# A change to a kernel

A Trainium2 kernel in raw Bass. Each change is traced through the code before it is run; then its result is given, and at the end why.

## The inputs

The reference program's inputs, by name, type and shape:

~~~text
x: float32 [64, 64, 256]
ctx_512: float32 [64, 64, 64]
L0_attn_Wq: float32 [256, 2048]
L0_attn_Wk: float32 [256, 2048]
L0_attn_Wv: float32 [256, 4096]
L0_attn_Wo: float32 [4096, 256]
L0_attn_Wa: float32 [256, 16]
L0_attn_Wb: float32 [256, 16]
L0_attn_qcw: float32 [2048, 4]
L0_attn_qcb: float32 [2048]
L0_attn_kcw: float32 [2048, 4]
L0_attn_kcb: float32 [2048]
L0_attn_vcw: float32 [4096, 4]
L0_attn_vcb: float32 [4096]
L0_ffn_w1: float32 [1024, 256]
L0_ffn_b1: float32 [1024]
L0_ffn_w2: float32 [256, 1024]
L0_ffn_b2: float32 [256]
~~~

## The kernel

This version passes the check below. Parts that the changes do not touch are left out, as marked.

~~~python
from contextlib import ExitStack
import numpy as np
import concourse.bass as bass
from concourse import mybir
ALU = mybir.AluOpType
ACT = mybir.ActivationFunctionType
F32 = mybir.dt.float32
F16 = mybir.dt.float16
AX_X = mybir.AxisListType.X
ds = bass.ds
P = 128
T = 64
E = 256
NB = 64
GT = 512
G = NB * T // GT
NP = GT // P
# ... lines 18 to 20 left out
F = 1024
# ... lines 22 to 50 left out
def build(nc, x, ctxT, ctxR, wall, wo, wab, cw, w1, b1, w2, b2, cst, out):
    ctx = ExitStack()
    with ctx:
        def sb(name, shape, dt=F32):
            return ctx.enter_context(nc.sbuf_tensor(name, shape, dt))
        def sem(name):
            return ctx.enter_context(nc.semaphore(name))
        WH = sb("WH", [P, 2, NH * 512], F16)
        WL = sb("WL", [P, 2, NH * 512], F16)
        WOS = sb("WOS", [P, 2, 2 * NH, E], F16)
# ... lines 61 to 64 left out
        ABH = sb("ABH", [P, 2, 32], F16)
        ABL = sb("ABL", [P, 2, 32], F16)
        W1 = sb("W1", [P, 2, F], F16)
        W2 = sb("W2", [P, FB, E], F16)
        B1 = sb("B1", [P, FB])
        B2 = sb("B2", [P, E])
        XP = sb("XP", [P, 2, NP, E])
        XN = sb("XN", [P, 2, NP, E])
        XB = sb("XB", [P, 2, 4, GT], F16)
        IDH = sb("IDH", [P, P], F16)
        MASKN = sb("MASKN", [P, 8, T], F16)
        XV = sb("XV", [P, 4, GT], F16)
        XK = sb("XK", [P, 4, GT], F16)
# ... lines 78 to 84 left out
        Y = sb("Y", [P, 4, GT])
        KQ = sb("KQ", [P, 2, 2, GT])
        SQ = sb("SQ", [P, GT])
        NEG = sb("NEG", [P, NP, BL])
        U0S = sb("U0S", [P, NP, T])
        M = sb("M", [P, 2, NP, T])
        KN = sb("KN", [P, 2, BL])
        BLN = sb("BLN", [P, BL])
        QL = sb("QL", [P, BL])
        KD = sb("KD", [P, BL])
        RI = sb("RI", [P, BL])
        KNL = sb("KNL", [P, BL])
        QNL = sb("QNL", [P, BL])
        ONES = sb("ONES", [P, BL])
        VB = sb("VB", [P, 64, 2, 9])
        MX = sb("MX", [P, 2, 8])
        SMALL = sb("SMALL", [P, 8])
        def dram(name, shape, dt=F32):
            return nc.dram_tensor(name, shape, dt).ap()
        NBAT = G * 2
        XHD = dram("XHD", [G, P, 4, GT], F16)
        EQD = dram("EQD", [G, P, NH, 256])
        BED = dram("BED", [P, G * 64])
        PGD = dram("PGD", [NBAT, P, 8, 512])
        QSD = dram("QSD", [NBAT, 8, NP, P])
        ED = dram("ED", [NBAT, P, BL * BL])
        KND = dram("KND", [NBAT, P, BL])
        QND = dram("QND", [NBAT, P, BL])
        X1D = dram("X1D", [G, P, NP, E])
        def scr(lo, n):
            return SCR[:, lo:lo + n]
        V = XN[:, 0].rearrange("p a e -> p (a e)").rearrange("p (b t) -> p b t", t=GT)
        VHL = XN[:, 0].rearrange("p a e -> p (a e)").bitcast(F16).rearrange("p (k b t) -> p k b t", k=2, t=GT)
        VW = XN[:, 1]
        ZG = XV[:, :, :].rearrange("p c t -> p (c t)").bitcast(F32).rearrange("p (n h) -> p n h", h=32)
        XKF = XK[:, :, :].rearrange("p c t -> p (c t)").bitcast(F32)
        LA = M[:, :, :, :].rearrange("p k a t -> p (k a t)").rearrange("p (n h) -> p n h", h=NH)
        BEA = XKF[:, 512:1024].rearrange("p (g h a) -> p g h a", g=G, a=NP)
        XVF = XV[:, :, :].rearrange("p c t -> p (c t)").bitcast(F32)
        WRAW = [KQ[:, :, :, :].rearrange("p s k t -> p (s k t)"), XP[:, :, :, :].rearrange("p s a e -> p (s a e)")]
        EQB = [XN[:, i].rearrange("p a e -> p (a e)").rearrange("p (h t) -> p h t", t=T) for i in range(2)]
        RHQ = [XB[:, i].rearrange("p c t -> p (c t)").bitcast(F32).rearrange("p (h t) -> p h t", t=T) for i in range(2)]
        TERN = Y[:, 0:2, :].rearrange("p b t -> p (b t)")
        GEX = Y[:, 0:2, :].rearrange("p k (n h) -> p k n h", h=NH)
        LTA = Y[:, 2, :].rearrange("p (n h) -> p n h", h=NH)
        LTM = Y[:, 3, :].rearrange("p (n h) -> p n h", h=NH)
        LP = scr(0, 1024).rearrange("p (j i) -> p j i", j=BL)
        LPD = scr(0, 1024 + BL + 1)[:, 0:BL * (BL + 1)].rearrange("p (j i) -> p j i", j=BL)[:, :, 0]
        LY = scr(1024, 1024).rearrange("p (j i) -> p j i", j=BL)
        LYD = scr(1024, 1024 + BL + 1)[:, 0:BL * (BL + 1)].rearrange("p (j i) -> p j i", j=BL)[:, :, 0]
        LT_ = scr(2048, 1024)
        PGK = [scr(3072 + 512 * i, 512) for i in range(2)]
        PGV = [scr(4096 + 512 * i, 512).rearrange("p (a k t) -> p a k t", a=NP, k=2) for i in range(2)]
        PGVF = [scr(4096 + 512 * i, 512) for i in range(2)]
        EN = [scr(5120 + 512 * i, 512).rearrange("p (l t) -> p l t", t=T) for i in range(2)]
        T1 = [scr(6144 + 512 * i, 512).rearrange("p (l t) -> p l t", t=T) for i in range(2)]
        EQM = [scr(7168 + 256 * i, 256) for i in range(2)]
        QS = [scr(7680 + 128 * i, 128) for i in range(2)]
        WHF, WLF = [w[:, :, :].rearrange("p c n -> p (c n)").bitcast(F32) for w in (WH, WL)]
        WOF = WOS[:, :, :, :].rearrange("p k n e -> p (k n e)").bitcast(F32)
        KG = [f.rearrange("p (c b g t) -> p c b g t", c=2, b=8, g=4) for f in (scr(0, 4096), WLF[:, 0:4096])]
        ES = [WLF[:, 4096 + 512 * n:4608 + 512 * n] for n in range(8)]
        PT = [WHF[:, 512 * n:512 * n + 512].rearrange("p (q s) -> p q s", q=4) for n in range(8)]
        HH = [WHF[:, 4096 + 1024 * n:5120 + 1024 * n].bitcast(F16).rearrange("p (f t) -> p f t", f=4) for n in range(2)]
        HL = [WHF[:, 6144 + 1024 * n:7168 + 1024 * n].bitcast(F16).rearrange("p (f t) -> p f t", f=4) for n in range(2)]
        H = [WOF[:, 2048 * n:2048 * n + 2048].rearrange("p (f t) -> p f t", f=4) for n in range(2)]
        XC = [WOF[:, 4096 + 1024 * n:5120 + 1024 * n].rearrange("p (a e) -> p a e", e=E) for n in range(3)]
        VBS = [VB, scr(4096, 1152).rearrange("p (n g d) -> p n g d", g=2, d=9)]
        VTS = [XVF[:, 512 * n:512 * n + 512].rearrange("p (b c) -> p b c", c=CD) for n in range(2)]
        QT = [KQ[:, n] for n in range(2)]
        RS = U0S[:, 0, 0:32]
        OB = M[:, 0].rearrange("p a t -> p (a t)").rearrange("p (n d) -> p n d", d=D8)
        ident = CST[:, C_ID:C_ID + 128]
        BANK = [ctx.enter_context(nc.psum_tensor(f"PS{i}", [P, GT], F32)) for i in range(8)]
        PJ = BANK[0:4]
        CH, VWB = BANK[4], BANK[5]
        AC = BANK[6:8]
        psN = CH[:, 0:128].rearrange("p (a t) -> p a t", a=NP)
        psU = CH[:, 128:384].rearrange("p (a t) -> p a t", a=NP)
        psQ = CH[:, 384:512]
        gram = CH[:, :].rearrange("p (a k t) -> p a k t", a=NP, k=2)
# ... lines 166 to 172 stand in the diff
            "pool": "rstd sq lane kg_zero vb_done rstd_a rstd_b hh_done b2_done",
            "act": """xh_done gate_s dec_exp tap0 tap1 tap2 tap3 silu0 silu1 silu2 silu3 vw_ev n_ev qs_ev qt_done xh2 exp_done pt_done gelu_done""",
            "dve": """ln_step xl_done z_done gate_v rhq_done conv0 conv1 conv2 conv3 m_done vl_done pg_done xa_done
                      ln_a ln_b xl2 mx_done sub_done rs_done ob_done nrm_done hl_done x3_done zero_e""",
            "pe": """tr_done gate_mm dec_mm proj0 proj1 proj2 proj3 vw_mm nu_mm qs_mm h_mm out_mm gr_mm
                     tr_a tr_b sc_mm pt_mm pv_mm f1_mm f2_mm""",
        }
        names += " ".join(owned.values()).split()
        S = {n: sem(n) for n in names}
        LW = [S[f"ld_w{n}"] for n in range(4)]
        def start_counts(eng, who):
            for n in owned[who].split():
                eng.sem_inc(S[n], 1)
        def at(count):
            return count + 1
        def heads(h, per=1, more=0):
            g, off = h
            return g * (NH * per) + (off * per + more + 1)
        def pairs(h, per=1, more=0):
            g, off = h
            return g * (8 * per) + ((off // 2) * per + more + 1)
        def quads(h, per=1, more=0):
            g, off = h
            return g * (4 * per) + ((off // 4) * per + more + 1)
        def batches(h, per=1, more=0):
            g, off = h
            return g * (2 * per) + ((off // 8) * per + more + 1)
        def groups(h, per=1, more=0):
            g, off = h
            return g * per + ((off // NH) * per + more + 1)
        def back(h, n=1):
            return (h[0], h[1] - n)
        def exists(h):
            return h is not None and (not isinstance(h[0], int) or 0 <= h[0] * NH + h[1] < NHEADS)
        def after(h, n):
            return not isinstance(h[0], int) or h[0] * NH + h[1] >= n
        DECB = [BANK[0:2], BANK[5:7]]
        UNITS = G * NP
        FIRST = NP
        AT_STEP = [1] * 8 + [2] * 10 + [0, 0]
        def units_of(v, k):
            if v is not None:
                return range(0)
            n0 = FIRST + sum(AT_STEP[:k[1]])
            return range(n0, n0 + AT_STEP[k[1]])
        def begins(v):
            return v is not None and isinstance(v[0], int) and v[0] * NH + v[1] == 0
        def schedule(eng, step):
            for k in range(NH + AHEAD):
                step(None, (0, k))
            for h in range(2):
                step((0, h), (0, h + NH + AHEAD))
            with eng.Fori(0, LOOPS) as g:
                for h in range(2, NH + 2):
                    step((g, h), (g, h + NH + AHEAD))
            for h in range(2, 2 * NH):
                step((LOOPS, h), (LOOPS, h + NH + AHEAD))
            step((G, 0), (G, NH + AHEAD))
        block = ctx.enter_context(nc.Block())
        @block.sync
        def _(sp):
            start_counts(sp, "sync")
            sp.dma_start(XP[:, 0], x[0]).then_inc(S["ld_x0"], 16)
            sp.dma_start(CST[:, :], cst).then_inc(S["ld_const"], 16)
            sp.dma_start(AB32[:, :, :], wab).then_inc(S["ld_const"], 16)
            sp.dma_start(CW[:, :, :], cw).then_inc(S["ld_const"], 16)
            sp.dma_start(B1[:, :], b1).then_inc(S["ld_const"], 16)
            sp.dma_start(B2[:, :], b2).then_inc(S["ld_const"], 16)
            sp.dma_start(XP[:, 1], x[1]).then_inc(S["ld_x1"], 16)
            for n in range(4):
                sp.dma_start(SCR[:, n * 2048:(n + 1) * 2048], wall[0][:, n * 2048:(n + 1) * 2048]).then_inc(LW[n], 16)
            for g in range(G):
                s = g % 2
                sp.wait_ge(S["xl_done"], at(2 * g + 2))
                sp.dma_start(XHD[g], XB[:, s, :, :]).then_inc(S[f"st_xh{s}"], 16)
                if g + 2 < G:
                    sp.wait_ge(S["ln_step"], at(13 * g + 13))
                    sp.dma_start(XP[:, s], x[g + 2]).then_inc(S[f"ld_x{s}"], 16)
                if g < 4:
                    sp.wait_ge(S["w_split"], g + 1)
                    sp.dma_start(SCR[:, g * 2048:(g + 1) * 2048], wall[1][:, g * 2048:(g + 1) * 2048]).then_inc(LW[g], 16)
                if g >= 4:
                    n = g - 4
                    sp.wait_ge(S["w_split"], n + 5)
                    sp.dma_start(SCR[:, n * 2048:(n + 1) * 2048], wo.rearrange("p n e -> p (n e)")[:, n * 2048:(n + 1) * 2048]).then_inc(LW[n], 16)
                if g == 4:
                    sp.dma_start(WRAW[0], w2).then_inc(S["ld_tern"], 16)
            sp.wait_ge(S["ln_step"], at(13 * G))
            sp.dma_start(WRAW[1], w1).then_inc(S["ld_tern"], 16)
# ... lines 262 to 385 left out
            def step(v, k):
# ... lines 387 to 392 left out
                if v is None and k[1] == 9:
                    sp.wait_ge(S["tern_done"], 7)
                    sp.dma_start(WRAW[1], w2).then_inc(S["ld_tern2"], 16)
# ... lines 396 to 408 left out
                if begins(v):
                    sp.wait_ge(S["tern_done"], 11)
# ... lines 411 to 453 left out
            def result(i):
                s = i % 3
                sp.wait_ge(S["x3_done"], at(2 * i + 2))
# ... lines 457 to 473 left out
            for s in range(3):
                sp.wait_ge(S[f"st_out{s}"], at(16 * ((G - s + 2) // 3)))
        @block.gpsimd
        def _(pool):
            start_counts(pool, "pool")
            nc.gpsimd.memset(MHALF[:, :], -0.5).then_inc(S["zeroed"], 1)
            pool.wait_ge(S["zeroed"], 1)
            nc.gpsimd.memset(ONES[:, :], 1.0).then_inc(S["zeroed"], 1)
            pool.wait_ge(S["zeroed"], 2)
            pool.wait_ge(S["ld_const"], 80)
            for g in range(G):
                pool.wait_ge(S["ln_step"], at(g * 13 + 9))
                nc.gpsimd.tensor_tensor(RSTD[:, 0], VE[:, 0], MHALF[:, 0:NP], ALU.pow).then_inc(S["rstd"], 1)
            pool.wait_ge(S["tern_sum"], 2)
            nc.gpsimd.partition_all_reduce(SMALL[:, 2:4], SMALL[:, 0:2], P, bass.bass_isa.ReduceOp.add).then_inc(S["tern_all"], 1)
            def lanes_begin(k):
                def done(n):
                    pool.wait_ge(S["lane"], batches(k, LANE_OPS, n))
                pool.wait_ge(S["ld_lp"], batches(k, 64, 64))
                pool.wait_ge(S["ld_bl"], batches(k, 64, 64))
                pool.nop(nofuse=True)
                nc.gpsimd.tensor_scalar(KD[:, :], LPD, 1e-24, None, ALU.max).then_inc(S["lane"], 1)
                pool.nop(nofuse=True)
                nc.gpsimd.memset(LY[:, :, :], 0.0).then_inc(S["lane"], 1)
                done(1)
                nc.gpsimd.tensor_tensor(RI[:, :], KD[:, :], MHALF[:, :], ALU.pow).then_inc(S["lane"], 1)
                done(2)
                pool.nop(nofuse=True)
                nc.gpsimd.memset(LYD, 1.0).then_inc(S["lane"], 1)
                done(3)
                nc.gpsimd.tensor_tensor(KNL[:, :], KD[:, :], RI[:, :], ALU.mult).then_inc(S["lane"], 1)
                done(5)
                nc.gpsimd.tensor_tensor(RI[:, :], RI[:, :], RI[:, :], ALU.mult).then_inc(S["lane"], 1)
                done(6)
                nc.gpsimd.tensor_tensor(RI[:, :], RI[:, :], BLN[:, :], ALU.mult).then_inc(S["lane"], 1)
                done(7)
                nc.gpsimd.tensor_tensor(LP, LP, RI[:, :][:, :, None].broadcast_to([P, BL, BL]), ALU.mult).then_inc(S["lane"], 1)
            def lanes_row(k, j):
                n, m = BL - 1 - j, j + 1
                t = LT_[:, 0:n * m].rearrange("p (i c) -> p i c", c=m)
                pool.wait_ge(S["lane"], batches(k, LANE_OPS, 8 + 2 * j))
                nc.gpsimd.tensor_tensor(t, LP[:, j, j + 1:BL][:, :, None].broadcast_to([P, n, m]),
                                        LY[:, j, 0:m][:, None, :].broadcast_to([P, n, m]), ALU.mult).then_inc(S["lane"], 1)
                pool.wait_ge(S["lane"], batches(k, LANE_OPS, 9 + 2 * j))
                nc.gpsimd.tensor_tensor(LY[:, j + 1:BL, 0:m], LY[:, j + 1:BL, 0:m], t, ALU.subtract).then_inc(S["lane"], 1)
            def lanes_end(k):
                pool.wait_ge(S["lane"], batches(k, LANE_OPS, LANE_OPS - 3))
                nc.gpsimd.tensor_tensor(LY, LY, RI[:, :][:, :, None].broadcast_to([P, BL, BL]), ALU.mult).then_inc(S["lane"], 1)
                pool.wait_ge(S["ld_ql"], batches(k, 16, 16))
                pool.nop(nofuse=True)
                nc.gpsimd.tensor_scalar(QL[:, :], QL[:, :], 1e-24, None, ALU.max).then_inc(S["lane"], 1)
                pool.wait_ge(S["lane"], batches(k, LANE_OPS, LANE_OPS - 1))
                nc.gpsimd.tensor_tensor(QNL[:, :], QL[:, :], MHALF[:, :], ALU.pow).then_inc(S["lane"], 1)
            def squares(k):
                pool.wait_ge(S["silu2"], heads(k, 1, 1))
                pool.wait_ge(S["qs_mm"], heads(k))
                nc.gpsimd.tensor_tensor(SQ[:, :], KQ[:, k[1] % 2, 1, :], KQ[:, k[1] % 2, 1, :], ALU.mult).then_inc(S["sq"], 1)
            def step(v, k):
                ph, kb = k[1] % 8, back(k, 8)
                if exists(kb):
                    if ph == 2:
                        lanes_begin(kb)
                    if ph >= 2:
                        for j in range(JCUT[ph - 2], JCUT[ph - 1]):
                            lanes_row(kb, j)
                    if ph == 7:
                        lanes_end(kb)
                if exists(back(k, 1)):
                    squares(back(k, 1))
            schedule(pool, step)
            for s in range(2):
                pool.wait_ge(S[f"st_pg{s}"], at(16 * (NHEADS // 2)))
            pool.wait_ge(S["st_le"], at(48 * 2 * G))
            nc.gpsimd.memset(scr(0, 4096), 0.0).then_inc(S["kg_zero"], 1)
            for b in range(4):
                pool.wait_ge(S[f"proj{b}"], at(NHEADS))
            pool.wait_ge(S["kg_zero"], at(1))
            nc.gpsimd.memset(WLF[:, 0:4096], 0.0).then_inc(S["kg_zero"], 1)
            pool.wait_ge(S["kg_zero"], at(2))
            pool.wait_ge(S["nu_mm"], at(NHEADS))
# ... lines 554 to 559 stand in the diff
                pool.wait_ge(S["zeroed"], 4 + 3 * n)
                nc.gpsimd.memset(v[64:128, :, 1, 8:9], 1.0).then_inc(S["zeroed"], 1)
                pool.wait_ge(S["zeroed"], 5 + 3 * n)
            def value_blocks(i):
                pool.wait_ge(S[f"ld_vt{i % 2}"], at(32 * (i // 2) + 32))
                if i >= 2:
                    pool.wait_ge(S["pv_mm"], at(4 * i - 4))
                for n in range(2):
                    pool.wait_ge(S["vb_done"], at(2 * i + n))
                    nc.gpsimd.tensor_copy(VBS[i % 2][64 * n:64 * n + 64, :, n, 0:8],
                                          VTS[i % 2][64 * n:64 * n + 64].rearrange("p b (k d) -> p (b k) d", d=D8)).then_inc(S["vb_done"], 1)
                pool.wait_ge(S["vb_done"], at(2 * i + 2))
            def rstd_rows(i):
                pool.wait_ge(S["ln_a"], at(13 * i + 9))
                nc.gpsimd.tensor_tensor(RSTD[:, 0], VE[:, 0], MHALF[:, 0:NP], ALU.pow).then_inc(S["rstd_a"], 1)
            def rstd_half(i, hf):
                cols = slice(2 * hf, 2 * hf + 2)
                pool.wait_ge(S["ln_b"], at(7 * (2 * i + hf) + 5))
                nc.gpsimd.tensor_tensor(RSTD[:, 1, cols], VE[:, 1, cols], MHALF[:, 0:2], ALU.pow).then_inc(S["rstd_b"], 1)
            def biased(i, hf):
                pool.wait_ge(S["ln_b"], at(7 * (2 * i + hf) + 7))
                xv = XC[i % 3][:, 2 * hf:2 * hf + 2, :]
                nc.gpsimd.tensor_tensor(xv, xv, B2[:, :][:, None, :].broadcast_to([P, 2, E]), ALU.add).then_inc(S["b2_done"], 1)
            def high_parts(i, hf):
                n = 2 * i + hf
                for f in range(4):
                    pool.wait_ge(S["gelu_done"], at(4 * n + f + 1))
                    pool.wait_ge(S["f2_mm"], at(max(n - 1, 0)))
                    nc.gpsimd.tensor_copy(HH[hf][:, f, :], H[hf][:, f, :]).then_inc(S["hh_done"], 1)
            rstd_rows(0)
            value_blocks(0)
            for i in range(G + 1):
                live, last, following = i < G, i > 0, i + 1 < G
                if last:
                    high_parts(i - 1, 0)
                    rstd_half(i - 1, 1)
                if following:
                    rstd_rows(i + 1)
                if last:
                    biased(i - 1, 1)
                    high_parts(i - 1, 1)
                if following:
                    value_blocks(i + 1)
                if live:
                    rstd_half(i, 0)
                    biased(i, 0)
        @block.scalar
        def _(act):
            start_counts(act, "act")
            A_ = nc.scalar
            def split(n):
                act.wait_ge(LW[n % 4], 16 * (n // 4 + 1))
                lo = (n % 4) * 2048
                dst = WH[:, n // 4, lo:lo + 2048] if n < 8 else WOS[:, 0].rearrange("p n e -> p (n e)")[:, lo:lo + 2048]
                A_.activation(dst, SCR[:, lo:lo + 2048], ACT.Copy, scale=WS).then_inc(S["w_hi"], 1)
            for g in range(G):
                s = g % 2
                if g >= 2:
                    act.wait_ge(S[f"st_xh{s}"], at(16 * (g // 2)))
                    act.wait_ge(S["gate_mm"], at(g - 1))
                for c in range(2):
                    act.wait_ge(S["tr_done"], at(2 * g + c + 1))
                    A_.activation(XB[:, s, c, :], PJ[2 * s + c][:, :], ACT.Copy).then_inc(S["xh_done"], 1)
                split(g)
            for n in range(8, 12):
                split(n)
            act.wait_ge(S["z_done"], at(G))
            act.wait_ge(S["gate_v"], at(2))
            A_.activation(GEX[:, 0], LTA, ACT.Exp, scale=-1.0).then_inc(S["gate_s"], 1)
            A_.activation(GEX[:, 1], ZG[:, :, 16:32], ACT.Exp, scale=-1.0).then_inc(S["gate_s"], 1)
            act.wait_ge(S["gate_v"], at(3))
            A_.activation(LTA, GEX[:, 0], ACT.Ln).then_inc(S["gate_s"], 1)
            def exponents(n):
                s = n % 2
                act.wait_ge(S["dec_mm"], at(n + 1))
                if n >= 2:
                    act.wait_ge(S[f"st_eq{s}"], at(16 * (n // 2)))
                for i in range(2):
                    ins = A_.activation(EQB[s][:, 8 * i:8 * i + 8, :], DECB[s][i][:, :].rearrange("p (h t) -> p h t", h=8), ACT.Exp)
                ins.then_inc(S["dec_exp"], 1)
# ... lines 640 to 661 left out
            def values(w, half):
# ... lines 663 to 667 left out
                for i in range(2):
                    a = 2 * half + i
                    l = 4 * (off % 8) + a
                    ins = A_.activation(VW[:, a, :], VWB[:, E * i:E * i + E], ACT.Copy, scale=KN[:, kn, l:l + 1])
# ... lines 672 to 682 left out
            def step(v, k):
                w, kp, kq = (None if v is None else back(v)), back(k), back(k, 2)
                if begins(v):
                    for s in range(2):
                        act.wait_ge(S[f"st_eq{s}"], at(8 * UNITS))
                    act.wait_ge(S["tern_done"], 11)
# ... lines 689 to 749 left out
            for i in range(G + 1):
                live, last, following = i < G, i > 0, i + 1 < G
                for u in range(8):
                    if live:
# ... lines 754 to 761 left out
                    if u == 6 and live:
                        ffn_rows(i, 0)
        @block.vector
        def _(dve):
            start_counts(dve, "dve")
            V_ = nc.vector
            dve.wait_ge(S["ld_const"], 80)
            V_.tensor_copy(ABH[:, :, :], AB32[:, :, :]).then_inc(S["conv_scaled"], 1)
            cwv = CW[:, :, :].rearrange("p h (b n) -> p (h b) n", n=5)[:, :, 0:4]
            V_.tensor_scalar(cwv, cwv, 1.0 / WS, None, ALU.mult).then_inc(S["conv_scaled"], 1)
            dve.wait_ge(S["conv_scaled"], 2)
            V_.tensor_tensor(ABL[:, :, :], AB32[:, :, :], ABH[:, :, :], ALU.subtract).then_inc(S["conv_scaled"], 1)
            V_.tensor_copy(IDH[:, :], ident).then_inc(S["conv_scaled"], 1)
            V_.tensor_scalar(MASKN[:, :, :], CST[:, C_MQ:C_MQ + 64][:, None, :].broadcast_to([P, 8, T]), 500.0, -500.0,
                             ALU.mult, ALU.add).then_inc(S["conv_scaled"], 1)
# ... lines 777 to 795 left out
            def gates_in(g):
                dve.wait_ge(S["gate_mm"], at(g + 1))
                V_.tensor_copy(ZG[:, NP * g:NP * g + NP, :], BANK[4 + g % 2][:, 0:128].rearrange("p (a n) -> p a n", a=NP)).then_inc(S["z_done"], 1)
            def split(n):
                dve.wait_ge(S["w_hi"], n + 1)
                sl = slice((n % 4) * 2048, (n % 4 + 1) * 2048)
                hi, lo = (WH[:, n // 4, sl], WL[:, n // 4, sl]) if n < 8 else [WOS[:, k].rearrange("p n e -> p (n e)")[:, sl] for k in range(2)]
                V_.scalar_tensor_tensor(lo, SCR[:, sl], WS, hi, ALU.mult, ALU.subtract).then_inc(S["w_split"], 1)
            for g in range(G):
# ... lines 805 to 816 left out
                if g:
                    split(g - 1)
# ... lines 819 to 825 left out
            for n in range(7, 12):
                split(n)
# ... lines 828 to 846 left out
            dve.wait_ge(S["ld_tern"], 32)
            for n in range(2):
                V_.tensor_reduce(SMALL[:, n:n + 1], WRAW[1 - n], AX_X, ALU.add, apply_absolute_value=True).then_inc(S["tern_sum"], 1)
            def ternary_scales():
                dve.wait_ge(S["tern_all"], 1)
                V_.tensor_scalar(SMALL[:, 4:6], SMALL[:, 2:4], 1.0 / (E * F), 1e-8, ALU.mult, ALU.max).then_inc(S["tern_done"], 1)
                dve.wait_ge(S["tern_done"], 1)
                V_.tensor_scalar(SMALL[:, 6:8], SMALL[:, 4:6], -0.5, None, ALU.mult).then_inc(S["tern_done"], 1)
                dve.wait_ge(S["tern_done"], 2)
                V_.tensor_scalar(SMALL[:, 0:2], SMALL[:, 4:6], 0.5, None, ALU.mult).then_inc(S["tern_done"], 1)
            def ternary(n, half):
                dst = (W1[:, :, :].rearrange("p c f -> p (c f)"), W2[:, :, :].rearrange("p f e -> p (f e)"))[n]
                cols = slice(1024 * half, 1024 * half + 1024)
                m = 3 + 4 * n + 2 * half
                if n:
                    dve.wait_ge(S["ld_tern2"], 16)
                dve.wait_ge(S["tern_done"], m)
                V_.tensor_scalar(TERN, WRAW[1][:, cols], SMALL[:, 6 + n:7 + n], None, ALU.is_lt).then_inc(S["tern_done"], 1)
                dve.wait_ge(S["tern_done"], m + 1)
                V_.scalar_tensor_tensor(dst[:, cols], WRAW[1][:, cols], SMALL[:, n:n + 1], TERN, ALU.is_gt, ALU.subtract).then_inc(S["tern_done"], 1)
# ... lines 867 to 976 left out
            def attended(i, p):
                n = 4 * i + p
                pv = PVB[:, 0:288].rearrange("p (n d) -> p n d", d=9)
# ... lines 980 to 984 left out
                V_.tensor_tensor(OB[:, :, :], pv[:, :, 0:8], RS[:, :][:, :, None].broadcast_to([P, 32, D8]), ALU.mult).then_inc(S["ob_done"], 1)
# ... lines 986 to 1000 left out
            def results(i, hf):
# ... lines 1002 to 1005 left out
                V_.tensor_tensor(xv, F2B[:, :].rearrange("p (a e) -> p a e", a=2), xv, ALU.add).then_inc(S["x3_done"], 1)
            arrived(0)
            normalized(0)
            for i in range(G + 2):
                live, last, following = i < G, 0 < i <= G, i + 1 < G
                for u in range(8):
                    if live:
# ... lines 1013 to 1015 left out
                    if u == 7 and live:
                        low_rows(i, 0)
                    if live:
# ... lines 1019 to 1027 left out
                    if u in (3, 5, 7) and live:
# ... lines 1029 to 1035 left out
                    if u == 5 and live:
                        moments(i, 0)
                    if u == 6 and live:
# ... lines 1039 to 1042 left out
        def _(pe):
            start_counts(pe, "pe")
            mm = nc.tensor.matmul
            pe.wait_ge(S["ld_const"], 80)
            pe.wait_ge(S["conv_scaled"], 5)
# ... lines 1048 to 1056 left out
            def gates(g):
# ... lines 1058 to 1061 left out
                for p in range(NP):
                    k = 0
                    for c in range(2):
                        for xi, wt in ((c, ABH), (2 + c, ABH), (c, ABL)):
                            ins = mm(BANK[4 + s][:, 32 * p:32 * p + 32], XB[:, s, xi, P * p:P * p + P], wt[:, c, :],
# ... lines 1067 to 1074 left out
            def decays(n):
# ... lines 1076 to 1078 left out
                for i in range(2):
                    mm(DECB[n % 2][i][:, :], CST[:, C_LE:C_LE + 128], RHQ[n % 2][:, 8 * i:8 * i + 8, :].rearrange("p a t -> p (a t)"),
                       start=True, stop=False)
                    ins = mm(DECB[n % 2][i][:, :], IDH[:, :], MASKN[:, :, :].rearrange("p h t -> p (h t)"), start=False, stop=True)
# ... lines 1083 to 1085 left out
            pe.wait_ge(S["w_split"], 12)
            pe.wait_ge(S["zeroed"], 2)
            def project(h, b, xb, loaded):
# ... lines 1089 to 1092 left out
                for c in range(2):
                    for wt, xi in ((WH, c), (WH, 2 + c), (WL, c)):
                        ins = mm(PJ[b][:, :], wt[:, c, w0:w0 + P], xb[:, xi, :], start=(n == 0), stop=(n == 5))
                        n += 1
                ins.then_inc(S[f"proj{b}"], 1)
            def values(w, half):
# ... lines 1099 to 1101 left out
                for i in range(2):
                    a = 2 * half + i
                    t = 0
                    for n in range(2):
                        for vk, wk in ((0, 0), (0, 1), (1, 0)):
                            ins = mm(VWB[:, E * i:E * i + E], VHL[:, vk, n, P * a:P * a + P], WOS[:, wk, 2 * (w[1] % NH) + n, :],
# ... lines 1108 to 1115 left out
            def off_diagonal(v):
# ... lines 1117 to 1120 left out
                for a in range(NP):
                    for n in range(2):
                        r = 64 * n
                        ins = mm(psN[r + 32:r + 64, a, :], PGV[s][r:r + 32, a, 0, 32:64], EN[u][r:r + 32, l0 + a, 0:32],
                                 start=True, stop=True, tile_position=(r, r + 32))
            def query_sums(k):
                pe.wait_ge(S["sq"], heads(k, 1, 1))
                pe.nop(nofuse=True)
                for a in range(NP):
                    ins = mm(psQ[32 * a:32 * a + 32, :], ONES[:, :], SQ[:, P * a:P * a + P], start=True, stop=True, tile_position=(0, 32 * a))
                ins.then_inc(S["qs_mm"], 1)
            def diagonal(v):
                u, s, l0 = (v[1] // 2) % 2, v[1] % 2, 4 * (v[1] % 2)
                for a in range(NP):
                    for n in range(2):
                        b = slice(64 * n, 64 * n + 64)
                        ins = mm(psU[b, a, :], EN[u][b, l0 + a, :], PGV[s][b, a, 1, :], start=(a == 0), stop=False,
                                 tile_position=(64 * n, 64 * n), skip_group_check=True)
                ins.then_inc(S["nu_mm"], 1)
            def correction(v, k):
# ... lines 1141 to 1144 left out
                for a in range(NP):
                    for n in range(2):
                        lo, hi = 64 * n, 64 * n + 32
                        ins = mm(psU[lo:lo + 32, a, :], NEG[hi:hi + 32, a, :], U0S[hi:hi + 32, a, :], start=False, stop=True,
                                 tile_position=(hi, lo), skip_group_check=True)
                ins.then_inc(S["h_mm"], 1)
            def outputs(w):
# ... lines 1152 to 1157 left out
                for a in range(NP):
                    for n in range(2):
                        b = slice(64 * n, 64 * n + 64)
                        ins = mm(AC[a // 2][b, E * (a % 2):E * (a % 2) + E], M[b, off % 2, a, :], VW[b, a, :],
                                 start=(off % NH == 0 and a % 2 == 0), stop=(off % NH == NH - 1), tile_position=(64 * n, 64 * n), skip_group_check=True)
                ins.then_inc(S["out_mm"], 1)
            def grams(v, k):
# ... lines 1165 to 1172 left out
                for a in range(NP):
                    for n in range(2):
                        c0 = P * a + 64 * n
                        ins = mm(gram[64 * n:64 * n + 64, a], KQ[:, s, 0, c0:c0 + 64], KQ[:, s, :, c0:c0 + 64], start=True, stop=True)
# ... lines 1177 to 1217 left out
            pe.wait_ge(S["tern_done"], 11)
            pe.wait_ge(S["vw_ev"], at(2 * NHEADS))
            def rows_transposed(i):
                pe.wait_ge(S["ln_a"], at(13 * i + 13))
                for c in range(2):
                    for p in range(NP):
                        ins = nc.tensor.transpose(TRB[c][:, P * p:P * p + P], XN[:, 0, p, P * c:P * c + P], ident)
                    ins.then_inc(S["tr_a"], 1)
            def half_transposed(i, hf):
                pe.wait_ge(S["ln_b"], at(7 * (2 * i + hf) + 7))
                for c in range(2):
                    for a in range(2):
                        ins = nc.tensor.transpose(TRB[1][:, HT * c + P * a:HT * c + P * a + P], XN[:, 1, 2 * hf + a, P * c:P * c + P], ident)
                ins.then_inc(S["tr_b"], 1)
            def scores(i, u):
                p, h = u // 2, u % 2
                pe.wait_ge(S["sub_done"], at(max(16 * i + 2 * u - 2, 0)))
                if u == 0:
                    pe.wait_ge(S["qt_done"], at(2 * i + 2))
                    pe.wait_ge(S[f"ld_kg{i % 2}"], at(512 * (i // 2) + 512))
                for c in range(2):
                    for n in range(2):
                        b = 2 * p + n
                        for j in range(2):
                            r = 2 * h + j
                            ins = mm(SCB[h][j][64 * n:64 * n + 64, 256 * c:256 * c + 256], QT[i % 2][32 * r:32 * r + 32, c, T * b:T * b + T],
                                     KG[i % 2][32 * r:32 * r + 32, c, b].rearrange("p g t -> p (g t)"), start=True, stop=True, tile_position=(32 * r, 64 * n))
                ins.then_inc(S["sc_mm"], 1)
            def transposes_of(i, u):
                if u in (1, 5) and i:
                    pe.wait_ge(S["gelu_done"], at(4 * (2 * i - 2 + u // 4) + 4))
                if u == 6 and i + 1 < G:
                    pe.wait_ge(S["qt_done"], at(2 * i + 4))
                for j in range(2):
                    n = 16 * i + 2 * u + j
                    pe.wait_ge(S["exp_done"], at(n + 1))
                    if n >= 2:
                        pe.wait_ge(S["pt_done"], at(n - 1))
                    if j == 1 and u == 3 and i:
                        pe.wait_ge(S["xl2"], at(2 * i))
                    if j == 1 and u == 7:
                        pe.wait_ge(S["xl2"], at(2 * i + 1))
                    for q in range(4):
                        ins = nc.tensor.transpose(TRB[j][:, P * q:P * q + P], ES[n % 8][:, P * q:P * q + P], ident)
                    ins.then_inc(S["pt_mm"], 1)
            def weighted(i, p):
                n = 4 * i + p
                pe.wait_ge(S["pt_done"], at(4 * n + 4))
                pe.wait_ge(S["ob_done"], at(n))
                if p == 0:
                    pe.wait_ge(S["vb_done"], at(2 * i + 2))
                for r in range(4):
                    for q in range(4):
                        kv = 4 * (q // 2) + r
                        for b2 in range(2):
                            col = (2 * kv + q % 2) * 18
                            ins = mm(PVB[64 * b2:64 * b2 + 64, col:col + 18], PT[(4 * n + r) % 8][:, q, 64 * b2:64 * b2 + 64],
                                     VBS[i % 2][:, 8 * (2 * p + b2) + kv].rearrange("p g d -> p (g d)"), start=True, stop=True)
                ins.then_inc(S["pv_mm"], 1)
            def hidden(i, hf):
                n = 2 * i + hf
                pe.wait_ge(S["xl2"], at(n + 1))
                for f in range(4):
                    if f >= 2:
                        pe.wait_ge(S["gelu_done"], at(4 * n + f - 1))
                    for e in range(2):
                        k = 0
                        for c in range(2):
                            for xi in (c, 2 + c):
                                ins = mm(TRB[f % 2][:, HT * e:HT * e + HT], W1[:, c, P * (2 * f + e):P * (2 * f + e) + P], XB[:, hf, xi, 0:HT],
                                         start=(k == 0), stop=(k == 3))
                                k += 1
                    ins.then_inc(S["f1_mm"], 1)
            def summed(i, hf, fs):
                n = 2 * i + hf
                for f in fs:
                    pe.wait_ge(S["hl_done"], at(4 * n + f // 2 + 1))
                    if f == 0:
                        pe.wait_ge(S["x3_done"], at(n))
                    for a in range(2):
                        for k, ht in enumerate((HH, HL)):
                            c0 = HT * (f % 2) + P * a
                            ins = mm(F2B[:, E * a:E * a + E], ht[hf][:, f // 2, c0:c0 + P], W2[:, f, :],
# ... lines 1301 to 1320 stand in the diff
                        if live:
                            pe.wait_ge(S["pt_done"], at(16 * i + 2 * u + 2))
                        hidden(i - 1, u // 4)
                    if u == 2 and last:
                        summed(i - 1, 0, range(0, 4))
                        if live:
                            pe.wait_ge(S["pt_done"], at(16 * i + 6))
                        else:
                            pe.wait_ge(S["gelu_done"], at(8 * i - 4))
                        half_transposed(i - 1, 1)
                    if u == 3 and last:
                        summed(i - 1, 0, range(4, 8))
                    if u == 5 and following:
                        pe.wait_ge(S["pt_done"], at(16 * i + 12))
                        rows_transposed(i + 1)
                    if u == 6 and last:
                        summed(i - 1, 1, range(0, 4))
                    if u == 6 and live:
                        pe.wait_ge(S["pt_done"], at(16 * i + 14))
                        half_transposed(i, 0)
                    if u == 7 and last:
                        summed(i - 1, 1, range(4, 8))
_NAMES = ["x", "ctxT", "ctxR", "wall", "wo", "wab", "cw", "w1", "b1", "w2", "b2", "cst"]
def kernel(**inp):
    import numpy as _np
    import concourse.bacc as _bacc
    from concourse import mybir as _mybir
    from concourse.bass_utils import run_bass_kernel_spmd as _run
    a = {k: _np.asarray(v) for k, v in inp.items()}
    x = a["x"].reshape(G, NP, P, E).transpose(0, 2, 1, 3)
    c = a["ctx_512"]
    ctxT = c.reshape(G, 8 * T, CD).transpose(0, 2, 1)
    ctxR = c.reshape(G, 8, T, CD).transpose(0, 2, 1, 3)
    wq = a["L0_attn_Wq"].reshape(E, NH, DK)
    wk = a["L0_attn_Wk"].reshape(E, NH, DK)
    wv = a["L0_attn_Wv"].reshape(E, NH, 2 * DK)
    wall = _np.concatenate([wq, wk, wv], axis=2).reshape(2, P, NH * 512)
    wo = a["L0_attn_Wo"].reshape(2 * NH, P, E).transpose(1, 0, 2)
    wab = _np.concatenate([a["L0_attn_Wa"], a["L0_attn_Wb"]], axis=1).reshape(2, P, 32).transpose(1, 0, 2)
    def taps(w, b, n):
        return _np.concatenate([w, b[:, None]], axis=1).reshape(NH, n, P, 5)
    cw = _np.concatenate([taps(a["L0_attn_qcw"], a["L0_attn_qcb"], 1), taps(a["L0_attn_kcw"], a["L0_attn_kcb"], 1),
                          taps(a["L0_attn_vcw"], a["L0_attn_vcb"], 2)], axis=1).transpose(2, 0, 1, 3).reshape(P, NH, 20)
    w1 = a["L0_ffn_w1"].T.reshape(2, P, F).transpose(1, 0, 2).reshape(P, 2 * F)
    w2 = a["L0_ffn_w2"].T.reshape(FB, P, E).transpose(1, 0, 2).reshape(P, FB * E)
    b1 = a["L0_ffn_b1"].reshape(FB, P).T
    b2 = _np.broadcast_to(a["L0_ffn_b2"][None, :], (P, E))
    vals = dict(x=x, ctxT=ctxT, ctxR=ctxR, wall=wall, wo=wo, wab=wab, cw=cw, w1=w1, b1=b1, w2=w2, b2=b2, cst=constants())
    nc = _bacc.Bacc("TRN2", target_bir_lowering=False, num_devices=1)
    arrays, args = {}, []
    for name in _NAMES:
        v = _np.ascontiguousarray(vals[name])
        arrays[f"in_{name}"] = v
        args.append(nc.dram_tensor(f"in_{name}", v.shape, _mybir.dt.from_np(v.dtype), kind="ExternalInput").ap())
    out = nc.dram_tensor("out", (G, P, NP, E), _mybir.dt.float32, kind="ExternalOutput").ap()
    build(nc, *args, out)
    r = _run(nc, [arrays], core_ids=[0])
    y = r.results[0]["out"]
    return y.transpose(0, 2, 1, 3).reshape(NB, T, E)
~~~

## The check

Each version is built for the chip and then run in the instruction-level simulator with its race detector on. The run must end, and the outputs must be finite and agree with the reference within bounds. A version can fail by a data race, a semaphore race, a deadlock, NaN or inf, wrong values, a read of memory that it has not written, or a refusal by the build. The simulator fills memory that was never written with NaN and refuses most reads of bytes that still belong to an earlier tile. The race detector takes semaphore waits and drains, with what follows from them, as order. Queue order serves between TensorE's matmuls and transposes, except in the row-tile case below; on another engine it does not order a compute instruction's write after an earlier compute instruction's read, whatever the distance. It also counts as data races, when nothing orders them, two engines on one PSUM bank and 32-partition quadrant, reads included; two matmuls from different row tiles of one tiling mode into one bank and quadrant; and two Pool instructions in which different Q7 cores both read or both write the same 16 partitions, the cores being counted from each operand's start partition. A wait on an engine's compute instruction covers its earlier compute instructions. Most reads of SBUF or PSUM bytes last written under another tensor's name are refused, padding included.

## Change 1, to the kernel above

~~~diff
--- before.py
+++ after.py
@@ -166,7 +166,7 @@
         SCB, TRB = [BANK[0:2], BANK[2:4]], BANK[4:6]
         PVB, F2B = BANK[6], BANK[7]
         HT = GT // 2
-        names = "ld_const ld_w0 ld_w1 ld_w2 ld_w3 ld_tern ld_tern2 w_split w_hi tern_sum tern_all tern_done zeroed conv_scaled".split()
+        names = "ld_const ld_w0 ld_w1 ld_w2 ld_w3 ld_tern ld_tern2 w_split w_hi tern_sum tern_all tern_done zeroed conv_scaled idle_zero".split()
         owned = {
             "sync": """ld_x0 ld_x1 st_xh0 st_xh1 st_eq0 st_eq1 st_be ld_xv ld_xk ld_eq0 ld_eq1 ld_pv0 ld_pv1 ld_en0 ld_en1 ld_t0 ld_t1
                        ld_kn0 ld_kn1 st_pg0 st_pg1 st_qs0 st_qs1 ld_lp ld_bl ld_ql st_le ld_xa st_x1 ld_y0 ld_y1 ld_y2 ld_kg0 ld_kg1 ld_vt0 ld_vt1 st_out0 st_out1 st_out2""",
@@ -554,6 +554,8 @@
             pool.wait_ge(S["m_done"], at(NHEADS))
             for n in range(2):
                 v = VBS[n]
+                if n == 0:
+                    nc.gpsimd.memset(SQ[:, :], 0.0).then_inc(S["idle_zero"], 1)
                 nc.gpsimd.memset(v[:, :, :, :], 0.0).then_inc(S["zeroed"], 1)
                 pool.wait_ge(S["zeroed"], 3 + 3 * n)
                 nc.gpsimd.memset(v[0:64, :, 0, 8:9], 1.0).then_inc(S["zeroed"], 1)
@@ -1301,20 +1303,36 @@
                                      start=(f == 0 and k == 0 and a == 0), stop=(f == FB - 1 and k == 1), skip_group_check=True)
                 if fs[-1] == FB - 1:
                     ins.then_inc(S["f2_mm"], 1)
+            idle = SQ[:, 0:P].bitcast(F16)
+            def keep_busy(n, bank=F2B):
+                for _ in range(n):
+                    mm(bank[:, 0:E], IDH[:, :], idle, start=False, stop=True, skip_group_check=True)
+            pe.wait_ge(S["idle_zero"], 1)
+            keep_busy(130, BANK[2])
             rows_transposed(0)
+            keep_busy(6, BANK[2])
             scores(0, 0)
             scores(0, 1)
             for i in range(G + 1):
                 live, last, following = i < G, i > 0, i + 1 < G
                 for u in range(8):
+                    fill = live and u not in (0, 4)
+                    if fill and u in (1, 5) and i:
+                        pe.wait_ge(S["x3_done"], at(2 * i - 2 + u // 4))
+                    if fill:
+                        keep_busy(5)
                     if u == 0 and last:
                         weighted(i - 1, 3)
                     if u in (2, 4, 6) and live:
                         weighted(i, u // 2 - 1)
+                    if fill:
+                        keep_busy(10 if u in (3, 7) else 4)
                     if u < 6 and live:
                         scores(i, u + 2)
                     if u >= 6 and following:
                         scores(i + 1, u - 6)
+                    if fill:
+                        keep_busy(12 if u in (1, 5) else 4)
                     if live:
                         transposes_of(i, u)
                     if u in (0, 4) and last:
~~~

### Trace

1. Hunks in order.
 - `names` gains `idle_zero`, owned by no start-count list.
 - Pool: under `n == 0`, `memset(SQ[:, :], 0.0)` increments `idle_zero` by 1, before the memset of `VB`.
 - PE: `idle = SQ[:, 0:P].bitcast(F16)`. `keep_busy` issues matmuls of `IDH` by `idle` into columns 0:256 of a bank, with `start=False`, `stop=True`; the default bank is `F2B`, which is `BANK[7]`.
 - PE: a wait on `idle_zero`, then 130 fillers into `BANK[2]` before `rows_transposed(0)` and 6 after it.
 - PE loop: `fill` when `live` and `u` is not 0 or 4. There is a wait on `x3_done` at u = 1 and 5 for i > 0, then three filler batches per u into bank 7.

2. Operands. `SQ[:, 0:P]` is 128 fp32, so the bitcast gives 256 fp16 elements, equal to E = 256. `IDH` is [128,128] fp16, and the output is [128,256] fp32, which is 1 KiB inside one 2 KiB bank. Contraction is over 128 partitions on both sides. The operands are legal.

3. Who writes `idle` before the first read? Pool's memset covers all 128 × 512 fp32 of `SQ` under the name SQ, and `pe.wait_ge(S["idle_zero"], 1)` stands before the first filler. The semaphore gets no start count and one increment, so the threshold 1 is met by that memset alone. `IDH` is written by DVE before `conv_scaled` reaches 5, on which PE waits at its start. No printed line writes either tensor later. Lines of the DVE tail are left out; nothing printed there names `SQ`.

4. Does the memset overrun a reader of `SQ`? The reader is `query_sums`, whose matmuls read `SQ[:, P * a:P * a + P]`. Pool has passed `pool.wait_ge(S["nu_mm"], at(NHEADS))`, the diagonal of the last head. `schedule` runs k ahead of v, so the last `query_sums` precedes that diagonal on PE, and the wait covers it. The last `squares` write is covered too, since `query_sums` waits on `sq`.

5. Pool neighbours. The earlier WLF memset is waited for through `kg_zero` at(2). The SQ memset and the full VB memset both begin at partition 0, so each core keeps its own 16 partitions. The next memsets `v[0:64...]` and `v[64:128...]` follow waits on `zeroed` 3 and 4, which cover earlier Pool instructions. The `zeroed` counts 3, 4, 5 and 6, 7, 8 are unchanged, as the new memset increments another name.

6. Can `idle_zero` hang? Its Pool predecessors wait on `proj`, `nu_mm` and `m_done` at their final counts, and on stores. The PE work among them precedes the new wait in program order. No printed Pool wait before the memset needs a tail matmul.

7. Fillers into `BANK[2]`: could an engine still be reading it? It is `PJ[2]`, evacuated in the head loop. Pool's `m_done` at(NHEADS) precedes `idle_zero`, so the DVE work of the last heads up to there is covered; the convolution of head k comes steps before the M of the same head. PE also waits `vw_ev` at(2 * NHEADS), the last ACT evacuation, which comes after that head's taps. The next users of bank 2 are `scores(0, 1)` with `start=True`, behind the fillers on the same queue. The fillers use the whole array and the scores use 32-row tiles, so they are not different row tiles of one tiling mode. Old values are finite, a zero is added, and the scores overwrite.

8. Fillers into bank 7 at i = 0. This bank was `AC[1]`. Is its last evacuation ordered? The first filler there is at u = 1, after `rows_transposed(0)`, which waits `ln_a` at 13. That is a DVE count from `normalized(0)`, and DVE's evacuation (`xa_done` is DVE's) comes earlier on its queue, so the wait covers it. The evacuation's own lines are left out. Columns 0:256 were written by `outputs` for a = 2 on both 64-partition halves, so nothing is unwritten.

9. Does a filler disturb the sum in `F2B`? `summed` has `start` only at f = 0, k = 0, a = 0. The Trainium skill's PSUM page says that such a matmul clears the bits of the whole bank, and that a matmul without it adds where the bit is set. The first matmul sets the bits of columns 0:256. Column 256 onward is overwritten by a = 1 in the same call, and fillers never touch it. Fillers between `range(0, 4)` at u = 2 and `range(4, 8)` at u = 3 therefore add zero to columns 0:256. `stop=True` in mid-group has no effect on the bits by the same page, and `skip_group_check=True` is given.

10. Bank 7 against the DVE read in `results`. Take i = 1. `summed(0, 0, range(4, 8))` ends u = 3, after that trip's fillers. u = 4 has none. At u = 5 the wait is at(2·1 − 2 + 1) = at(1), the first result. `summed(0, 1, range(4, 8))` ends u = 7. At i = 2, u = 0 has none, and u = 1 waits at(2), the second result. For a middle i the counts are 2i − 2 and 2i − 1, matching `summed`'s own `x3_done` at(n) for n = 2i − 2 and 2i − 1. At i = 1, u = 1 the threshold at(0) is met by the start count. At i = G no filler runs. Every read of the bank stands between a finished sum and a wait.

11. Do the moved waits close a cycle? The same counts were awaited before by `summed` at u = 2 and u = 6, so PE now blocks a little earlier. At u = 1, PE has issued `scores(i, 2)`, `weighted(i - 1, 3)`, `transposes_of(i, 0)` and `hidden(i - 1, 0)`; the awaited sum was issued at u = 7 of the previous trip. At u = 5, PE has issued `scores(i, 6)`, `weighted(i, 1)` and `hidden(i - 1, 1)`; the awaited sum was issued at u = 3. A hang needs DVE to place `results` behind work on `scores(i, 3)` or `scores(i, 7)`, or behind `weighted(i, 2)`. The DVE lines that place it are left out. Nothing printed shows such a place: `low_rows(i, 0)` at DVE u = 7 aligns DVE's trips with PE's, so DVE has several units of scores to run on.

12. Weighing. Zero data, covered columns and the two `x3_done` waits leave no visible fault. The riskiest new access is the bank 7 filler against DVE's read of `F2B`, closed by `pe.wait_ge(S["x3_done"], at(2 * i - 2 + u // 4))` with no filler at u = 0 and 4. The residual doubt is a hang from the earlier waits, which is not shown by any printed line. The forecast is a pass.

Verdict before the run: it passes the check (chance of passing: 80 in 100).

### Result

The version passed the check. It also gave the right result on a Trainium2 chip.

## Why change 1 passed

A near version failed with a data race:

~~~text
PsumBankConflict: PSUM bank conflict (core 0): DVE READ(PS6) and the earlier PE WRITE(PS6) both use PSUM bank 6, partitions 0-31, and nothing orders them: the earlier instruction is PE instruction #12446 and engine DVE is only synchronized with PE instructions through #12440.
Prior Instruction I-18480 :  PE Matmult out=[dt.float32@PS6_set+288:[[512, 128], [1, 224]]] in=[dt.float16@W1_set:[[2048, 128], [1, 224]], dt.float16@IDH_set:[[128, 128], [1, 128]]] start_tensor_calc=True stop_tensor_calc=True tile_size=(128, 128) tile_position=(0, 0) 
[cut]
~~~

From that version to this one (the hunks that bear on the fault; 2 others are left out):

~~~diff
--- before.py
+++ after.py
@@ -1302,9 +1304,12 @@
                 if fs[-1] == FB - 1:
                     ins.then_inc(S["f2_mm"], 1)
-            def keep_busy(n):
+            idle = SQ[:, 0:P].bitcast(F16)
+            def keep_busy(n, bank=F2B):
                 for _ in range(n):
-                    mm(PVB[:, 288:GT], IDH[:, :], W1[:, 0, 0:GT - 288], start=True, stop=True)
-            keep_busy(160)
+                    mm(bank[:, 0:E], IDH[:, :], idle, start=False, stop=True, skip_group_check=True)
+            pe.wait_ge(S["idle_zero"], 1)
+            keep_busy(130, BANK[2])
             rows_transposed(0)
+            keep_busy(6, BANK[2])
             scores(0, 0)
             scores(0, 1)
@@ -1312,16 +1317,22 @@
                 live, last, following = i < G, i > 0, i + 1 < G
                 for u in range(8):
+                    fill = live and u not in (0, 4)
+                    if fill and u in (1, 5) and i:
+                        pe.wait_ge(S["x3_done"], at(2 * i - 2 + u // 4))
+                    if fill:
+                        keep_busy(5)
                     if u == 0 and last:
                         weighted(i - 1, 3)
                     if u in (2, 4, 6) and live:
                         weighted(i, u // 2 - 1)
-                    if live:
-                        keep_busy(6)
+                    if fill:
+                        keep_busy(10 if u in (3, 7) else 4)
                     if u < 6 and live:
                         scores(i, u + 2)
                     if u >= 6 and following:
                         scores(i + 1, u - 6)
+                    if fill:
+                        keep_busy(12 if u in (1, 5) else 4)
                     if live:
-                        keep_busy(16 if u in (1, 5) else 4)
                         transposes_of(i, u)
                     if u in (0, 4) and last:
~~~

The weak place is bank 7, where the fillers share `F2B` with the sum that DVE reads in `results`. At u = 3 and u = 7 the last `summed` of a half follows that u's fillers. None runs at u = 0 or 4. At u = 1 and 5 `pe.wait_ge(S["x3_done"], at(2 * i - 2 + u // 4))` asks for the counts 2i − 2 and 2i − 1, exactly those reached when `results` has read the halves finished at the previous u = 7 and at u = 3. Between the two calls of a half the fillers land on an open sum, but `idle` is zero and `start=False`, so they add zero (the accumulation rule is on the PSUM page).

The near version wrote `PVB[:, 288:GT]` in bank 6 at every u of a live trip, also right after `weighted`, with no wait. Its message shows DVE synchronized through PE #12440 and a filler at #12446, six later. That fits the last of `keep_busy(6)` after `weighted`, with `attended` as the likely reader; the message does not print it. Columns 288 and up are disjoint from `PVB[:, 0:288]`, but the rule, in the message and on the PSUM page, counts bank and quadrant. The change moves the fillers to bank 7 and bank 2 and adds the `x3_done` waits. A version with bank 7 and no such wait was not run.

The trace in hindsight. The forecast was right. Step 10 decided it: recounted, thresholds 2i − 2 at u = 1 and 2i − 1 at u = 5 match the results owed, and no filler stands at u = 0 or 4. Step 9 closed the open sum correctly. Step 11's list of what a hang needs is too short: `weighted(i, 0)` also stands behind the new wait at u = 1 and before `summed`'s own wait at u = 2, so `results` placed behind its `attended` would hang too. 

Steps 7 and 8 rested on left-out lines: the evacuations of `PJ[2]` and `AC[1]`. So did step 3, for the DVE tail, and step 11, where the alignment of DVE's trips with PE's is a guess from `low_rows(i, 0)`. The pass settles step 11's doubt, since no hang occurred, and the race detector reported nothing on banks 2 and 7 for steps 7 and 8.

To carry over. When filler matmuls are put into a PSUM bank that another engine reads, check by bank and quadrant, not by column, that every read is finished before the next filler. If the bank holds an open sum, check also that the filler adds exactly zero without `start`.
